# Reordering the start-up of a fused graph-attention kernel: attention-vector loads moved to the GpSimd queue, tensor-engine warm-up, row-score matmuls interleaved with the x transposes

A Trainium2 kernel in raw Bass, reviewed for correctness before it was run.

## The reference

~~~python
import numpy as np
import jax
import jax.numpy as jnp
def _softmax(x, axis=-1):
    return jax.nn.softmax(x, axis=axis)
def _gelu(x):
    return jax.nn.gelu(x, approximate=True)
def _silu(x):
    return jax.nn.silu(x)
def _sigmoid(x):
    return jax.nn.sigmoid(x)
def _layernorm(x, axis=-1, eps=1e-05):
    m = jnp.mean(x, axis=axis, keepdims=True)
    v = jnp.var(x, axis=axis, keepdims=True)
    return (x - m) / jnp.sqrt(v + eps)
def _scatter_add(tgt, idx, src, axis=0):
    return tgt.at[idx].add(src)
def _segment_sum(src, seg, n):
    return jax.ops.segment_sum(src, seg, n)
kernel_name = 'mk_adj_resnorm_d1_adj_r2_415a81'
def setup_inputs(seed: int=0):
    np.random.seed(seed)
    _w = jnp.asarray
    def _rec_inputs():
        import jax
        import jax.numpy as jnp
        _gk = jax.random.key(seed)
        x = 0.0002279 + 0.9999 * jax.random.normal(jax.random.fold_in(_gk, 1), (4096, 128), jnp.float32)
        _a = jax.random.bernoulli(jax.random.fold_in(_gk, 2), 0.00195312, (4096, 4096))
        _a = jnp.logical_or(_a, jnp.swapaxes(_a, -1, -2))
        _a = jnp.logical_or(_a, jnp.eye(4096, dtype=bool))
        adj = _a.astype(jnp.int32)
        return (x, adj)
    x, adj = _rec_inputs()
    def _L0_gnn_setup():
        import jax, jax.numpy as jnp
        import numpy as np
        N, D = (4096, 128)
        key = jax.random.key(seed)
        k1, k2, k3 = jax.random.split(key, 3)
        adj = jax.random.randint(k1, (N, N), 0, 2, dtype=jnp.int32)
        emb = jax.random.normal(k2, (N, D), dtype=jnp.float32)
        attn = jax.random.normal(k3, (2 * D, 1), dtype=jnp.float32)
        return {'adj': adj, 'emb': emb, 'attn': attn}
    _L0_gnn_all = _L0_gnn_setup()
    _L0_gnn_in = {k: v for k, v in _L0_gnn_all.items() if k in ('attn',)}
    del _L0_gnn_all
    return {'x': x, 'adj': adj, 'L0_gnn_attn': _L0_gnn_in['attn']}
def reference(x, adj, L0_gnn_attn):
    import jax
    import jax.numpy as jnp
    def _L0_gnn_ref(adj, emb, attn):
        import jax, jax.numpy as jnp
        import numpy as np
        N, D = (4096, 128)
        d = emb.shape[1]
        s_i = emb @ attn[:d]
        s_j = emb @ attn[d:]
        e = jax.nn.leaky_relu(s_i + s_j.T, negative_slope=0.2)
        neg_inf = jnp.float32(-1000000000.0)
        e = e + jnp.where(adj > 0, jnp.float32(0.0), neg_inf)
        alpha = jax.nn.softmax(e, axis=1)
        return alpha @ emb
    x = _layernorm(x + _L0_gnn_ref(adj, x, L0_gnn_attn), axis=-1)
    return x
_drawn_inputs = setup_inputs
def setup_inputs(seed=0):
    import zlib
    import numpy as np
    out = dict(_drawn_inputs(seed))
    spreads = {}
    factors = {}
    for name, (base, spread) in spreads.items():
        noise = np.random.default_rng([zlib.crc32(name.encode()), seed]).standard_normal(out[name].shape)
        drawn = base * np.exp(spread * noise) if base else spread * noise
        out[name] = jnp.asarray(drawn.astype(out[name].dtype))
    for name, factor in factors.items():
        out[name] = (out[name] * factor).astype(out[name].dtype)
    return out
~~~

## The kernel before

This version passed the check below.

~~~python
import concourse.bass as bass
from concourse import mybir
from contextlib import ExitStack
def gat_kernel(nc: bass.Bass, x: bass.AP, adj: bass.AP, attn: bass.AP, out: bass.AP):
    fp32 = mybir.dt.float32
    i32 = mybir.dt.int32
    u8 = mybir.dt.uint8
    u32 = mybir.dt.uint32
    ALU = mybir.AluOpType
    ACT = mybir.ActivationFunctionType
    X = mybir.AxisListType.X
    P = 128
    N, D = x.shape
    D1 = D + 1
    PITCH = D + 2
    Q = 4
    B = 32
    K = 4
    F = 2
    QC = F * B * K
    STRIPE = Q * QC
    STRIPES = N // STRIPE
    SC = F * K
    CHUNKS = STRIPES * SC
    TILES = N // P
    T = 8
    ROWS = T * P
    BLOCKS = N // ROWS
    H = 2
    UROWS = ROWS // H
    G = UROWS // B
    UNITS = STRIPES * H
    ADJ_SLOTS = 4
    BYTE_SLOTS = 4
    W_SLOTS = 8
    TURN_AT = [4, 7]
    HALVED = 2
    HC = HALVED * SC
    LAST = 5
    GROUP = 2
    SLOPE = 0.2
    EPS = 1e-5
    NEG_INF = -1e9
    LEAST = 1e-37
    MOST = 1e28
    BANK = 512
    RB = N // BANK
    S_J_COL = 2 * P
    S_I_BANK = [4, 5, 0, 1, 2, 3, 6, 7]
    adj_v = adj.rearrange("(u g a) (st q c) -> u st q a g c", g=G, a=B, q=Q, c=QC)
    xj_v = x.rearrange("(st q f b k) d -> q st b f (k d)", q=Q, f=F, b=B, k=K)
    xi_v = x.rearrange("(t p) d -> p t d", p=P)
    out_v = out.rearrange("(t p) d -> p t d", p=P)
    with ExitStack() as ctx:
        def sb(name, shape, dt):
            return ctx.enter_context(nc.sbuf_tensor(name, shape, dt))
        def sem(name):
            return ctx.enter_context(nc.semaphore(name))
        adj_in = sb("adj_in", [P, ADJ_SLOTS, G, QC], i32)
        mask_bytes = sb("mask_bytes", [P, BYTE_SLOTS, G, QC], u8)
        mask_t = sb("mask_t", [P, 2, F, ROWS, K], u8)
        weights = sb("weights", [P, W_SLOTS, ROWS], fp32)
        x_raw = sb("x_raw", [P, CHUNKS, D], fp32)
        xj = sb("xj", [P, CHUNKS, PITCH], fp32)
        q_row = sb("q_row", [P, N], fp32)
        prod = sb("prod", [P, CHUNKS, D], fp32)
        unused = sb("unused", [P, T, D], fp32)
        y = sb("y", [P, T, D], fp32)
        attn_i = sb("attn_i", [P, 1], fp32)
        attn_iw = sb("attn_iw", [P, P], fp32)
        attn_j = sb("attn_j", [P, D], fp32)
        ident = sb("ident", [P, P], fp32)
        ones = sb("ones", [P, P], fp32)
        s_j = sb("s_j", [P, CHUNKS], fp32)
        r_j = sb("r_j", [P, CHUNKS], fp32)
        d_j = sb("d_j", [P, CHUNKS], fp32)
        smax = sb("smax", [P, 2], fp32)
        shift = sb("shift", [P, 3], fp32)
        rden = sb("rden", [P, T], fp32)
        total = sb("total", [P, T], fp32)
        neg_mean = sb("neg_mean", [P, T], fp32)
        square_sum = sb("square_sum", [P, T], fp32)
        variance = sb("variance", [P, T], fp32)
        half = sb("half", [P, T], fp32)
        rstd = sb("rstd", [P, T], fp32)
        half_moments = sb("half_moments", [P, T, 6], fp32)
        moments = sb("moments", [P, T, 2], fp32)
        offset = sb("offset", [P, T], fp32)
        sig_bias = sb("sig_bias", [P, 1], fp32)
        worst = sb("worst", [P, T + 2], fp32)
        again = sb("again", [1, 1], i32)
        attn_col = sb("attn_col", [P, 1], fp32)
        attn_row = sb("attn_row", [P, D], fp32)
        s_i = sb("s_i", [P, TILES], fp32)
        neg_max = sb("neg_max", [P, 2], fp32)
        den = sb("den", [P, 2], fp32)
        deviation = sb("deviation", [P, 2], fp32)
        eps = sb("eps", [P, 1], fp32)
        xT_slot = W_SLOTS - N // ROWS
        xT = weights[:, xT_slot:, :].rearrange("p w i -> p (w i)")
        xi = prod
        rows = adj_in[:, :, :, :].rearrange("p s g c -> p s (g c)")
        adj_rows = rows[:, 0, :]
        scores = rows[:, 1, :].bitcast(fp32)
        leaky = rows[:, 2, :].bitcast(fp32)
        turned = rows[:, 3, :].bitcast(fp32)
        s_j_row = q_row
        banks = [ctx.enter_context(nc.psum_tensor(f"bank{i}", [P, BANK], fp32)) for i in range(8)]
        x_loaded = [sem(f"x_loaded{st}") for st in range(STRIPES)]
        attn_j_loaded = sem("attn_j_loaded")
        attn_loaded = sem("attn_loaded")
        first_half_loaded = sem("first_half_loaded")
        adj_loaded = [sem(f"adj_loaded{i}") for i in range(ADJ_SLOTS)]
        xi_loaded = sem("xi_loaded")
        y_free = sem("y_free")
        ident_zeroed = sem("ident_zeroed")
        consts_ready = sem("consts_ready")
        attn_wide = sem("attn_wide")
        xT_in_psum = sem("xT_in_psum")
        xT_ready = sem("xT_ready")
        s_i_in_psum = sem("s_i_in_psum")
        products_ready = sem("products_ready")
        s_j_ready = sem("s_j_ready")
        last_s_j_in_psum = sem("last_s_j_in_psum")
        first_bytes_ready = sem("first_bytes_ready")
        row_max_ready = sem("row_max_ready")
        max_turned = sem("max_turned")
        max_found = sem("max_found")
        max_spread = sem("max_spread")
        shift_ready = sem("shift_ready")
        factors_ready = sem("factors_ready")
        s_i_ready = sem("s_i_ready")
        q_ready = sem("q_ready")
        xj_scaled = sem("xj_scaled")
        bytes_ready = sem("bytes_ready")
        mask_ready = sem("mask_ready")
        weights_ready = sem("weights_ready")
        weights_used = sem("weights_used")
        tile_summed = sem("tile_summed")
        den_ready = sem("den_ready")
        rden_ready = sem("rden_ready")
        y_ready = sem("y_ready")
        total_ready = sem("total_ready")
        mean_ready = sem("mean_ready")
        squares_ready = sem("squares_ready")
        half_moments_ready = sem("half_moments_ready")
        moments_ready = sem("moments_ready")
        variance_ready = sem("variance_ready")
        rstd_ready = sem("rstd_ready")
        offset_ready = sem("offset_ready")
        out_ready = sem("out_ready")
        worst_ready = sem("worst_ready")
        worst_turned = sem("worst_turned")
        worst_found = sem("worst_found")
        again_ready = sem("again_ready")
        attn_again = sem("attn_again")
        wide_again = sem("wide_again")
        x_turned = sem("x_turned")
        x_turned_ready = sem("x_turned_ready")
        s_j_in_psum = sem("s_j_in_psum")
        s_j_row_ready = sem("s_j_row_ready")
        s_i_products = sem("s_i_products")
        adj_rows_free = sem("adj_rows_free")
        adj_rows_loaded = sem("adj_rows_loaded")
        score_step = sem("score_step")
        scores_ready = sem("scores_ready")
        probs_ready = sem("probs_ready")
        probs_turned = sem("probs_turned")
        turned_ready = sem("turned_ready")
        sum_ready = sem("sum_ready")
        row_step = sem("row_step")
        mean_again = sem("mean_again")
        squares_again = sem("squares_again")
        deviation_ready = sem("deviation_ready")
        scale_ready = sem("scale_ready")
        row_out_ready = sem("row_out_ready")
        row_stored = sem("row_stored")
        block = ctx.enter_context(nc.Block())
        @block.sync
        def _(sp):
            for st in range(STRIPES):
                for q in range(Q):
                    sp.dma_start(x_raw[B * q:B * (q + 1), st * SC:(st + 1) * SC, :].rearrange("b (f k) d -> b f (k d)", f=F),
                                 xj_v[q, st, :, :, :]).then_inc(x_loaded[st], 16)
                if st == 0:
                    sp.dma_start(attn_j[:], attn[D:2 * D, :].rearrange("d o -> o d").broadcast_to([P, D])
                                 ).then_inc(attn_j_loaded, 16)
            sp.dma_start(attn_i[:], attn[0:D, :]).then_inc(attn_loaded, 16)
            sp.dma_start(attn_col[:], attn[D:2 * D, :]).then_inc(attn_loaded, 16)
            def load_unit(ib, u):
                for q in range(Q):
                    sp.dma_start(adj_in[B * q:B * (q + 1), u % ADJ_SLOTS, :, :],
                                 adj_v[bass.ds(ib * H + u % H, 1), u // H, q, :, :, :].rearrange("o a g c -> (o a) g c")
                                 ).then_inc(adj_loaded[u % ADJ_SLOTS], 16)
            for g, loaded in ((slice(0, G // 2), first_half_loaded), (slice(G // 2, G), adj_loaded[0])):
                for q in range(Q):
                    sp.dma_start(adj_in[B * q:B * (q + 1), 0, g, :], adj_v[0, 0, q, :, g, :]).then_inc(loaded, 16)
            for u in range(1, ADJ_SLOTS):
                load_unit(0, u)
            for u in range(ADJ_SLOTS, UNITS):
                if u == ADJ_SLOTS:
                    sp.wait_ge(first_bytes_ready, 2)
                else:
                    sp.wait_ge(bytes_ready, u - ADJ_SLOTS)
                load_unit(0, u)
            sp.wait_ge(s_j_ready, STRIPES)
            sp.dma_start(xi[:, 0:T, :], xi_v[:, 0:T, :]).then_inc(y_free, 16)
            def load_block(ib):
                for u in range(UNITS):
                    sp.wait_ge(bytes_ready, ib * UNITS + (u - ADJ_SLOTS))
                    load_unit(ib, u)
            load_block(1)
            sp.dma_start(xi[:, T:, :], xi_v[:, T:, :]).then_inc(xi_loaded, 16)
            with sp.Fori(2, BLOCKS) as ib:
                load_block(ib)
            sp.wait_ge(again_ready, 1)
            with sp.If(sp.value_load(again[0:1, 0:1], min_val=0, max_val=1) > 0):
                sp.dma_start(attn_row[:], attn[0:D, :].rearrange("d o -> o d").broadcast_to([P, D])).then_inc(attn_again, 16)
                with sp.Fori(0, TILES) as t:
                    sp.wait_ge(adj_rows_free, t + 1)
                    sp.dma_start(adj_rows, adj[bass.ds(t * P, P), :]).then_inc(adj_rows_loaded, 16)
        @block.gpsimd
        def _(pool):
            nc.gpsimd.memset(ident[:], 0.0).then_inc(ident_zeroed, 1)
            nc.gpsimd.memset(ones[:], 1.0)
            nc.gpsimd.memset(half[:], -0.5)
            nc.gpsimd.memset(sig_bias[:], -100.0)
            nc.gpsimd.memset(eps[:], EPS)
            nc.gpsimd.memset(worst[:], 0.0).then_inc(worst_ready, 1)
            pool.wait_ge(ident_zeroed, 1)
            nc.gpsimd.affine_select(out=ident[:], in_=ident[:], compare_op=ALU.not_equal, fill=1.0, base=0,
                                    pattern=[[-1, P]], channel_multiplier=1).then_inc(consts_ready, 1)
            def statistics(call, t0, n):
                g = slice(t0, t0 + n)
                pool.wait_ge(total_ready, call + 1)
                nc.gpsimd.tensor_scalar(neg_mean[:, g], total[:, g], -1.0 / D, 0.0,
                                        ALU.mult, ALU.add).then_inc(mean_ready, 1)
                pool.wait_ge(squares_ready, call + 1)
                nc.gpsimd.tensor_scalar(variance[:, g], square_sum[:, g], 1.0 / D, EPS,
                                        ALU.mult, ALU.add).then_inc(variance_ready, 1)
                pool.wait_ge(variance_ready, call + 1)
                nc.gpsimd.tensor_tensor(rstd[:, g], variance[:, g], half[:, g], ALU.pow).then_inc(rstd_ready, 1)
                pool.wait_ge(rstd_ready, call + 1)
                nc.gpsimd.tensor_tensor(offset[:, g], neg_mean[:, g], rstd[:, g], ALU.mult).then_inc(offset_ready, 1)
            for ib in range(BLOCKS - 1):
                statistics(ib, 0, T)
            half_n = half[:, 0:GROUP]
            for g in range(T // GROUP):
                v = slice(g * GROUP, (g + 1) * GROUP)
                pool.wait_ge(moments_ready, (g + 1) * GROUP)
                nc.gpsimd.tensor_scalar(variance[:, v], moments[:, v, 1], 1.0, EPS,
                                        ALU.mult, ALU.add)
                nc.gpsimd.tensor_scalar(neg_mean[:, v], moments[:, v, 0], -1.0, 0.0,
                                        ALU.mult, ALU.add).then_inc(variance_ready, 1)
                pool.wait_ge(variance_ready, BLOCKS + g)
                nc.gpsimd.tensor_tensor(rstd[:, v], variance[:, v], half_n, ALU.pow).then_inc(rstd_ready, 1)
                pool.wait_ge(rstd_ready, BLOCKS + g)
                nc.gpsimd.tensor_tensor(offset[:, v], neg_mean[:, v], rstd[:, v], ALU.mult).then_inc(offset_ready, 1)
        @block.scalar
        def _(act):
            for m in range(CHUNKS // K):
                act.wait_ge(xT_in_psum, m + 1)
                nc.scalar.copy(xT[:, m * BANK:(m + 1) * BANK], banks[m % 4][:, :]).then_inc(xT_ready, 1)
            act.wait_ge(shift_ready, 1)
            nc.scalar.activation(d_j[:], s_j[:], ACT.Exp, bias=shift[:, 1:2], scale=SLOPE).then_inc(factors_ready, 1)
            nc.scalar.activation(r_j[:], s_j[:], ACT.Exp, bias=shift[:, 0:1], scale=1 - SLOPE)
            nc.scalar.activation(xj[:, :, D], s_j[:], ACT.Exp, bias=shift[:, 1:2], scale=SLOPE)
            q_row_v = q_row[:, :].rearrange("p (st q f b k) -> p st f k q b", q=Q, f=F, b=B, k=K)
            def s_i_piece(rb):
                act.wait_ge(s_i_in_psum, rb + 1)
                nc.scalar.activation(q_row_v[:, rb // F, rb % F, :, :, :],
                                     banks[S_I_BANK[rb]][:, :].rearrange("p (k q b) -> p k q b", k=K, q=Q),
                                     ACT.Relu, bias=shift[:, 2:3]).then_inc(s_i_ready, 1)
            def q_factors(first, last):
                nc.scalar.activation(q_row[:, first:last], q_row[:, first:last], ACT.Exp,
                                     scale=SLOPE - 1).then_inc(q_ready, 1)
            for rb in range(ROWS // BANK):
                s_i_piece(rb)
            act.wait_ge(s_i_ready, ROWS // BANK)
            for h in range(H):
                q_factors(h * UROWS, (h + 1) * UROWS)
            for rb in range(ROWS // BANK, RB):
                s_i_piece(rb)
            def to_bytes(ib, st, first=False):
                for h in range(H):
                    u = st * H + h
                    if first and u == 0:
                        continue
                    act.wait_ge(adj_loaded[u % ADJ_SLOTS], 16 * Q * (ib * (UNITS // ADJ_SLOTS) + u // ADJ_SLOTS + 1))
                    if not first:
                        act.wait_ge(mask_ready, ib * UNITS + (u - BYTE_SLOTS + 1))
                    nc.scalar.activation(mask_bytes[:, u % BYTE_SLOTS, :, :], adj_in[:, u % ADJ_SLOTS, :, :],
                                         ACT.Sigmoid, bias=sig_bias[:], scale=200.0).then_inc(bytes_ready, 1)
            def sum_rows(call, ib, t0, n):
                act.wait_ge(y_ready, ib * T + (t0 + n))
                for t in range(t0, t0 + n):
                    last = nc.scalar.activation(unused[:, t, :], y[:, t, :], ACT.Identity, accum_out=total[:, t:t + 1])
                last.then_inc(total_ready, 1)
            def sum_squares(call, t0, n):
                act.wait_ge(mean_ready, call + 1)
                for t in range(t0, t0 + n):
                    last = nc.scalar.activation(unused[:, t, :], y[:, t, :], ACT.Square, bias=neg_mean[:, t:t + 1],
                                                accum_out=square_sum[:, t:t + 1])
                last.then_inc(squares_ready, 1)
            def normalise(call, ib, t0, n):
                act.wait_ge(offset_ready, call + 1)
                for t in range(t0, t0 + n):
                    last = nc.scalar.activation(y[:, t, :], y[:, t, :], ACT.Identity, bias=offset[:, t:t + 1],
                                                scale=rstd[:, t:t + 1])
                last.then_inc(out_ready, 1)
                act.wait_ge(out_ready, call + 1)
                act.wait_ge(xi_loaded, 16)
                act.dma_start(out_v[:, bass.ds(ib * T + t0, n), :], y[:, t0:t0 + n, :]).then_inc(y_free, 16)
            to_bytes(0, 0, first=True)
            to_bytes(0, 1, first=True)
            to_bytes(0, 2)
            act.wait_ge(s_i_ready, RB)
            q_factors(ROWS, N)
            to_bytes(0, 3)
            with act.Fori(1, BLOCKS) as ib:
                to_bytes(ib, 0)
                to_bytes(ib, 1)
                sum_rows(ib - 1, ib - 1, 0, T)
                to_bytes(ib, 2)
                sum_squares(ib - 1, 0, T)
                to_bytes(ib, 3)
                normalise(ib - 1, ib - 1, 0, T)
            ib = BLOCKS - 1
            for g in range(T // GROUP):
                normalise(ib + g, ib, g * GROUP, GROUP)
            act.wait_ge(y_free, 16 * (1 + ib + T // GROUP))
            act.wait_ge(again_ready, 1)
            with act.If(act.value_load(again[0:1, 0:1], min_val=0, max_val=1) > 0):
                for m in range(TILES // 4):
                    act.wait_ge(x_turned, m + 1)
                    nc.scalar.copy(turned[:, m * BANK:(m + 1) * BANK], banks[m % 4][:, :]).then_inc(x_turned_ready, 1)
                for rb in range(RB):
                    act.wait_ge(s_j_in_psum, rb + 1)
                    nc.scalar.copy(s_j_row[:, rb * BANK:(rb + 1) * BANK], banks[rb][:, :]).then_inc(s_j_row_ready, 1)
                with act.Fori(0, TILES) as t:
                    act.wait_ge(scores_ready, t + 1)
                    nc.scalar.activation(scores, scores, ACT.Exp, bias=neg_max[:, 1:2],
                                         accum_out=den[:, 0:1]).then_inc(probs_ready, 1)
                    for m in range(CHUNKS // 4):
                        act.wait_ge(probs_turned, t * (CHUNKS // 4) + (m + 1))
                        nc.scalar.copy(turned[:, m * BANK:(m + 1) * BANK], banks[m % 4][:, :]).then_inc(turned_ready, 1)
                    act.wait_ge(mean_again, t + 1)
                    nc.scalar.activation(unused[:, 0, :], y[:, 0, :], ACT.Square, bias=neg_mean[:, 0:1],
                                         accum_out=square_sum[:, 0:1]).then_inc(squares_again, 1)
                    act.wait_ge(squares_again, t + 1)
                    nc.scalar.activation(deviation[:, 0:1], square_sum[:, 0:1], ACT.Sqrt, bias=eps[:],
                                         scale=1.0 / D).then_inc(deviation_ready, 1)
                    act.wait_ge(scale_ready, t + 1)
                    nc.scalar.activation(y[:, 1, :], y[:, 0, :], ACT.Identity, bias=offset[:, 0:1],
                                         scale=deviation[:, 1:2]).then_inc(row_out_ready, 1)
                    act.wait_ge(row_out_ready, t + 1)
                    act.dma_start(out[bass.ds(t * P, P), :], y[:, 1, :]).then_inc(row_stored, 16)
                    act.wait_ge(row_stored, 16 * t + 16)
        @block.vector
        def _(dve):
            dve.wait_ge(attn_j_loaded, 16)
            for st in range(STRIPES):
                if st < STRIPES - 1:
                    dve.wait_ge(x_loaded[st], 16 * Q)
                    c = slice(st * SC, (st + 1) * SC)
                    nc.vector.tensor_tensor(prod[:, c, :], x_raw[:, c, :], attn_j[:].unsqueeze(1).broadcast_to([P, SC, D]),
                                            ALU.mult).then_inc(products_ready, 1)
                if st >= 1:
                    c = slice((st - 1) * SC, st * SC)
                    dve.wait_ge(products_ready, st)
                    nc.vector.reduce_sum(s_j[:, c], prod[:, c, :], X).then_inc(s_j_ready, 1)
            dve.wait_ge(attn_loaded, 32)
            dve.wait_ge(consts_ready, 1)
            nc.vector.tensor_scalar(attn_iw[:], ones[:], attn_i[:], None, ALU.mult).then_inc(attn_wide, 1)
            def first_bytes(half):
                g = slice(half * G // 2, (half + 1) * G // 2)
                dve.wait_ge(adj_loaded[0] if half else first_half_loaded, 16 * Q)
                nc.vector.tensor_scalar(mask_bytes[:, 0, g, :], adj_in[:, 0, g, :], 0.0, None,
                                        ALU.is_gt).then_inc(first_bytes_ready, 1)
            first_bytes(0)
            dve.wait_ge(last_s_j_in_psum, 1)
            nc.vector.tensor_copy(s_j[:, CHUNKS - SC:CHUNKS], banks[7][:, S_J_COL:S_J_COL + SC]).then_inc(s_j_ready, 1)
            dve.wait_ge(s_j_ready, STRIPES)
            nc.vector.reduce_max(smax[:, 0:1], s_j[:], X).then_inc(row_max_ready, 1)
            dve.wait_ge(max_turned, 1)
            nc.vector.reduce_max(smax[0:1, 1:2], banks[7][0:1, 0:P], X).then_inc(max_found, 1)
            first_bytes(1)
            dve.wait_ge(max_spread, 1)
            nc.vector.tensor_scalar(shift[:, 0:1], banks[7][:, P:P + 1], SLOPE - 1, None, ALU.mult)
            nc.vector.tensor_scalar(shift[:, 1:2], banks[7][:, P:P + 1], -SLOPE, None, ALU.mult)
            nc.vector.tensor_copy(shift[:, 2:3], banks[7][:, P:P + 1]).then_inc(shift_ready, 1)
            def scale_xj(st):
                c = slice(st * SC, (st + 1) * SC)
                nc.vector.tensor_tensor(xj[:, c, 0:D], x_raw[:, c, :], d_j[:, c].unsqueeze(2).broadcast_to([P, SC, D]),
                                        ALU.mult).then_inc(xj_scaled, 1)
            def turn_unit(ib, st, h, first=False):
                u = st * H + h
                if first:
                    dve.wait_ge(first_bytes_ready, 2)
                else:
                    dve.wait_ge(bytes_ready, ib * UNITS + u)
                src = mask_bytes[:, u % BYTE_SLOTS, :, :].bitcast(u32).rearrange("p g (f w) -> p g f w", w=B)
                dst = mask_t[:, st % 2, :, :, :].rearrange("p f i k -> p f (i k)").bitcast(u32)
                nc.vector.transpose(dst[:, :, h * UROWS:(h + 1) * UROWS].rearrange("p f (g a) -> p g f a", a=B),
                                    src).then_inc(mask_ready, 1)
            def residual(ib, final=False):
                dve.wait_ge(y_free, 16 * ib + 16)
                for t in range(T):
                    if t < T - 1:
                        dve.wait_ge(tile_summed, ib * (T - 1) + (t + 1))
                    else:
                        dve.wait_ge(weights_used, ib * CHUNKS + CHUNKS)
                    nc.vector.tensor_scalar(rden[:, t:t + 1], banks[t][:, D:D1], LEAST, None, ALU.max).then_inc(den_ready, 1)
                    dve.wait_ge(den_ready, ib * T + (t + 1))
                    nc.vector.reciprocal(rden[:, t:t + 1], rden[:, t:t + 1]).then_inc(rden_ready, 1)
                    dve.wait_ge(rden_ready, ib * T + (t + 1))
                    nc.vector.scalar_tensor_tensor(y[:, t, :], banks[t][:, 0:D], rden[:, t:t + 1],
                                                   xi[:, bass.ds(ib * T + t, 1), :].rearrange("p o d -> p (o d)"),
                                                   ALU.mult, ALU.add).then_inc(y_ready, 1)
                    if final:
                        dve.wait_ge(y_ready, ib * T + (t + 1))
                        nc.vector.bn_stats(half_moments[:, t, :], y[:, t, :]).then_inc(half_moments_ready, 1)
                        dve.wait_ge(half_moments_ready, t + 1)
                        nc.vector.bn_aggr(moments[:, t, :], half_moments[:, t, :]).then_inc(moments_ready, 1)
                dve.wait_ge(worst_ready, ib + 1)
                nc.vector.tensor_tensor(worst[:, 0:T], worst[:, 0:T], rden[:], ALU.max).then_inc(worst_ready, 1)
            def weigh(ib, c, rows, first=False):
                if not first or c >= W_SLOTS:
                    dve.wait_ge(weights_used, ib * CHUNKS + (c - W_SLOTS + 1))
                nc.vector.scalar_tensor_tensor(
                    weights[:, c % W_SLOTS, rows], q_row[:, bass.ds(ib * ROWS + rows.start, rows.stop - rows.start)],
                    r_j[:, c:c + 1], mask_t[:, c // SC % 2, c % SC // K, rows, c % K],
                    ALU.max, ALU.mult).then_inc(weights_ready, 1)
            def stripe(ib, st, first=False, final=False):
                dve.wait_ge(mask_ready, ib * UNITS + (st + 1) * H)
                for s in range(SC):
                    c = st * SC + s
                    weigh(ib, c, slice(0, ROWS), first)
                    if s in TURN_AT and not (final and st == STRIPES - 1):
                        dve.wait_ge(weights_ready, ib * CHUNKS + (st * SC + HC))
                        if st + 1 < STRIPES:
                            turn_unit(ib, st + 1, TURN_AT.index(s))
                        else:
                            turn_unit(ib + 1, 0, TURN_AT.index(s))
                    if first and s == 2 and st + 1 < STRIPES:
                        scale_xj(st + 1)
                    if not first and c == W_SLOTS - LAST - 1:
                        residual(ib - 1)
            for st in range(HALVED):
                for h in range(H):
                    if st == 0:
                        turn_unit(0, 0, h, first=h == 0)
                        if h == 0:
                            dve.wait_ge(factors_ready, 1)
                            scale_xj(0)
                        dve.wait_ge(q_ready, h + 1)
                    dve.wait_ge(mask_ready, st * H + h + 1)
                    for s in range(SC):
                        if st == 0 and h == 0 and s == xT_slot:
                            dve.wait_ge(s_i_in_psum, RB)
                        weigh(0, st * SC + s, slice(h * UROWS, (h + 1) * UROWS), first=True)
                        if h == 0 and s == SC // 2:
                            scale_xj(st + 1)
                        if h == 1 and s in TURN_AT:
                            if st >= 1:
                                dve.wait_ge(weights_ready, 2 * st * SC)
                            turn_unit(0, st + 1, TURN_AT.index(s))
            for st in range(HALVED, STRIPES):
                stripe(0, st, first=True)
            dve.wait_ge(q_ready, H + 1)
            with dve.Fori(1, BLOCKS - 1) as ib:
                for st in range(STRIPES):
                    stripe(ib, st)
            for st in range(STRIPES):
                stripe(BLOCKS - 1, st, final=True)
            residual(BLOCKS - 1, final=True)
            dve.wait_ge(worst_ready, BLOCKS + 1)
            nc.vector.reduce_max(worst[:, T:T + 1], worst[:, 0:T], X).then_inc(worst_found, 1)
            dve.wait_ge(worst_turned, 1)
            nc.vector.reduce_max(worst[0:1, T + 1:T + 2], banks[0][0:1, 0:P], X).then_inc(worst_found, 1)
            dve.wait_ge(worst_found, 2)
            nc.vector.tensor_scalar(again[:], worst[0:1, T + 1:T + 2], MOST, None, ALU.is_gt).then_inc(again_ready, 1)
            dve.wait_ge(again_ready, 1)
            with dve.If(dve.value_load(again[0:1, 0:1], min_val=0, max_val=1) > 0):
                dve.wait_ge(attn_again, 16)
                nc.vector.tensor_scalar(attn_iw[:], ones[:], attn_col[:], None, ALU.mult).then_inc(wide_again, 1)
                nc.vector.tensor_tensor(leaky.rearrange("p (t d) -> p t d", t=TILES), xi[:],
                                        attn_row[:].unsqueeze(1).broadcast_to([P, TILES, D]),
                                        ALU.mult).then_inc(s_i_products, 1)
                dve.wait_ge(s_i_products, 1)
                nc.vector.reduce_sum(s_i[:], leaky.rearrange("p (t d) -> p t d", t=TILES), X).then_inc(adj_rows_free, 1)
                dve.wait_ge(adj_rows_free, 1)
                dve.wait_ge(s_j_row_ready, RB)
                with dve.Fori(0, TILES) as t:
                    nc.vector.tensor_scalar(scores, s_j_row[:], s_i[:, bass.ds(t, 1)], None, ALU.add).then_inc(score_step, 1)
                    dve.wait_ge(score_step, t * 4 + 1)
                    nc.vector.scalar_tensor_tensor(leaky, scores, SLOPE, scores, ALU.mult, ALU.max).then_inc(score_step, 1)
                    dve.wait_ge(score_step, t * 4 + 2)
                    dve.wait_ge(adj_rows_loaded, 16 * t + 16)
                    nc.vector.tensor_scalar(scores, adj_rows, 0.0, NEG_INF, ALU.is_le, ALU.mult).then_inc(adj_rows_free, 1)
                    dve.wait_ge(adj_rows_free, t + 2)
                    nc.vector.tensor_tensor(scores, scores, leaky, ALU.add).then_inc(score_step, 1)
                    dve.wait_ge(score_step, t * 4 + 3)
                    nc.vector.reduce_max(neg_max[:, 0:1], scores, X).then_inc(score_step, 1)
                    dve.wait_ge(score_step, t * 4 + 4)
                    nc.vector.tensor_scalar(neg_max[:, 1:2], neg_max[:, 0:1], -1.0, None, ALU.mult).then_inc(scores_ready, 1)
                    dve.wait_ge(sum_ready, t + 1)
                    nc.vector.reciprocal(den[:, 1:2], den[:, 0:1]).then_inc(row_step, 1)
                    dve.wait_ge(row_step, t * 4 + 1)
                    nc.vector.scalar_tensor_tensor(y[:, 0, :], banks[4][:, 0:D], den[:, 1:2],
                                                   xi[:, bass.ds(t, 1), :].rearrange("p o d -> p (o d)"),
                                                   ALU.mult, ALU.add).then_inc(row_step, 1)
                    dve.wait_ge(row_step, t * 4 + 2)
                    nc.vector.reduce_sum(total[:, 0:1], y[:, 0, :], X).then_inc(row_step, 1)
                    dve.wait_ge(row_step, t * 4 + 3)
                    nc.vector.tensor_scalar(neg_mean[:, 0:1], total[:, 0:1], -1.0 / D, None, ALU.mult).then_inc(mean_again, 1)
                    dve.wait_ge(deviation_ready, t + 1)
                    nc.vector.reciprocal(deviation[:, 1:2], deviation[:, 0:1]).then_inc(row_step, 1)
                    dve.wait_ge(row_step, t * 4 + 4)
                    nc.vector.tensor_tensor(offset[:, 0:1], neg_mean[:, 0:1], deviation[:, 1:2],
                                            ALU.mult).then_inc(scale_ready, 1)
                    dve.wait_ge(row_stored, 16 * t + 16)
        @block.tensor
        def _(pe):
            pe.wait_ge(consts_ready, 1)
            for m in range(CHUNKS // K):
                if m % F == 0:
                    pe.wait_ge(x_loaded[m // F], 16 * Q)
                if m >= 4:
                    pe.wait_ge(xT_ready, m - 3)
                for k in range(K):
                    last = nc.tensor.transpose(banks[m % 4][:, k * P:(k + 1) * P], x_raw[:, m * K + k, :], ident[:])
                last.then_inc(xT_in_psum, 1)
            def s_i_piece(rb):
                nc.tensor.matmul(banks[S_I_BANK[rb]][:, :], attn_iw[:], xT[:, rb * BANK:(rb + 1) * BANK],
                                 start=True, stop=True).then_inc(s_i_in_psum, 1)
            pe.wait_ge(attn_loaded, 32)
            pe.wait_ge(xT_ready, CHUNKS // K)
            for s in range(SC):
                c = CHUNKS - SC + s
                last = nc.tensor.matmul(banks[7][:, S_J_COL + s:S_J_COL + s + 1], xT[:, c * P:(c + 1) * P],
                                        attn_col[:], start=True, stop=True)
            last.then_inc(last_s_j_in_psum, 1)
            pe.wait_ge(attn_wide, 1)
            s_i_piece(0)
            pe.wait_ge(row_max_ready, 1)
            nc.tensor.transpose(banks[7][0:1, 0:P], smax[:, 0:1], ident[:]).then_inc(max_turned, 1)
            pe.wait_ge(max_found, 1)
            nc.tensor.matmul(banks[7][:, P:P + 1], ones[0:1, :], smax[0:1, 1:2], start=True, stop=True).then_inc(max_spread, 1)
            for rb in range(1, RB):
                if S_I_BANK[rb] == 7:
                    pe.wait_ge(shift_ready, 1)
                s_i_piece(rb)
            def product(c, t):
                return nc.tensor.matmul(banks[t][:, 0:D1], weights[:, c % W_SLOTS, t * P:(t + 1) * P],
                                        xj[:, c, 0:D1], start=(c == 0), stop=(c == CHUNKS - 1))
            def row_block(ib, first=False):
                for c in range(HC if first else 0, CHUNKS - LAST):
                    if first and c % SC == 0:
                        pe.wait_ge(xj_scaled, c // SC + 1)
                    pe.wait_ge(weights_ready, ib * CHUNKS + (HC + c + 1))
                    for t in range(T):
                        if c == 0:
                            pe.wait_ge(y_ready, (ib - 1) * T + (t + 1))
                        last = product(c, t)
                    last.then_inc(weights_used, 1)
                for t in range(T):
                    for c in range(CHUNKS - LAST, CHUNKS):
                        if t == 0:
                            pe.wait_ge(weights_ready, ib * CHUNKS + (HC + c + 1))
                        last = product(c, t)
                        if t == T - 1:
                            last.then_inc(weights_used, 1)
                    if t < T - 1:
                        last.then_inc(tile_summed, 1)
            for st in range(HALVED):
                pe.wait_ge(xj_scaled, st + 1)
                for h in range(H):
                    if st == 0:
                        pe.wait_ge(s_i_ready, RB if h else RB - 2)
                    for s in range(SC):
                        pe.wait_ge(weights_ready, (st * H + h) * SC + s + 1)
                        for t in range(h * T // H, (h + 1) * T // H):
                            last = product(st * SC + s, t)
                        if h == H - 1:
                            last.then_inc(weights_used, 1)
            row_block(0, first=True)
            with pe.Fori(1, BLOCKS) as ib:
                row_block(ib)
            pe.wait_ge(worst_found, 1)
            nc.tensor.transpose(banks[0][0:1, 0:P], worst[:, T:T + 1], ident[:]).then_inc(worst_turned, 1)
            pe.wait_ge(again_ready, 1)
            with pe.If(pe.value_load(again[0:1, 0:1], min_val=0, max_val=1) > 0):
                for m in range(TILES // 4):
                    if m >= 4:
                        pe.wait_ge(x_turned_ready, m - 3)
                    for k in range(4):
                        last = nc.tensor.transpose(banks[m % 4][:, k * P:(k + 1) * P], xi[:, m * 4 + k, :], ident[:])
                    last.then_inc(x_turned, 1)
                pe.wait_ge(x_turned_ready, TILES // 4)
                pe.wait_ge(wide_again, 1)
                for rb in range(RB):
                    nc.tensor.matmul(banks[rb][:, :], attn_iw[:], turned[:, rb * BANK:(rb + 1) * BANK],
                                     start=True, stop=True).then_inc(s_j_in_psum, 1)
                pe.wait_ge(s_j_row_ready, RB)
                with pe.Fori(0, TILES) as t:
                    pe.wait_ge(probs_ready, t + 1)
                    for m in range(CHUNKS // 4):
                        if m >= 4:
                            pe.wait_ge(turned_ready, t * (CHUNKS // 4) + (m - 3))
                        for k in range(4):
                            c = m * 4 + k
                            last = nc.tensor.transpose(banks[m % 4][:, k * P:(k + 1) * P],
                                                       scores[:, c * P:(c + 1) * P], ident[:])
                        last.then_inc(probs_turned, 1)
                    pe.wait_ge(turned_ready, t * (CHUNKS // 4) + CHUNKS // 4)
                    for c in range(CHUNKS):
                        last = nc.tensor.matmul(banks[4][:, 0:D], turned[:, c * P:(c + 1) * P], xi[:, c, :],
                                                start=(c == 0), stop=(c == CHUNKS - 1))
                    last.then_inc(sum_ready, 1)
_INS = ['x', 'adj', 'L0_gnn_attn']
def kernel(**inputs):
    import numpy as _np
    import concourse.bacc as _bacc
    from concourse import mybir as _mybir
    from concourse.bass_utils import run_bass_kernel_spmd as _run
    nc = _bacc.Bacc("TRN2", target_bir_lowering=False, num_devices=1)
    arrays, args = {}, []
    for name in _INS:
        a = _np.ascontiguousarray(inputs[name])
        arrays[f"in_{name}_dram"] = a
        args.append(nc.dram_tensor(f"in_{name}_dram", a.shape, _mybir.dt.from_np(a.dtype), kind="ExternalInput").ap())
    args.append(nc.dram_tensor("out_0_dram", (4096, 128), _mybir.dt.float32, kind="ExternalOutput").ap())
    gat_kernel(nc, *args)
    r = _run(nc, [arrays], core_ids=[0])
    return r.results[0]["out_0_dram"]
~~~

## The change

The change shortens the time before the first weighted product. The small attention-vector loads leave the sync queue, so the x and adjacency loads run back to back. Fourteen throwaway transposes warm the tensor engine, and the row-score matmuls start as soon as their slice of xT has been copied, with a new bank order that keeps the early pieces clear of the transpose banks. ScalarE and VectorE are reordered so that the work on the critical path (shift, factors, first half of q) comes before most of the byte conversion and the late score pieces.

~~~diff
--- before.py
+++ after.py
@@ -45,9 +45,10 @@
     MOST = 1e28
     BANK = 512
     RB = N // BANK
     S_J_COL = 2 * P
-    S_I_BANK = [4, 5, 0, 1, 2, 3, 6, 7]
+    S_I_BANK = [4, 5, 6, 0, 1, 2, 3, 7]
+    WARM = 14
     adj_v = adj.rearrange("(u g a) (st q c) -> u st q a g c", g=G, a=B, q=Q, c=QC)
     xj_v = x.rearrange("(st q f b k) d -> q st b f (k d)", q=Q, f=F, b=B, k=K)
     xi_v = x.rearrange("(t p) d -> p t d", p=P)
     out_v = out.rearrange("(t p) d -> p t d", p=P)
@@ -181,13 +182,8 @@
             for st in range(STRIPES):
                 for q in range(Q):
                     sp.dma_start(x_raw[B * q:B * (q + 1), st * SC:(st + 1) * SC, :].rearrange("b (f k) d -> b f (k d)", f=F),
                                  xj_v[q, st, :, :, :]).then_inc(x_loaded[st], 16)
-                if st == 0:
-                    sp.dma_start(attn_j[:], attn[D:2 * D, :].rearrange("d o -> o d").broadcast_to([P, D])
-                                 ).then_inc(attn_j_loaded, 16)
-            sp.dma_start(attn_i[:], attn[0:D, :]).then_inc(attn_loaded, 16)
-            sp.dma_start(attn_col[:], attn[D:2 * D, :]).then_inc(attn_loaded, 16)
             def load_unit(ib, u):
                 for q in range(Q):
                     sp.dma_start(adj_in[B * q:B * (q + 1), u % ADJ_SLOTS, :, :],
                                  adj_v[bass.ds(ib * H + u % H, 1), u // H, q, :, :, :].rearrange("o a g c -> (o a) g c")
@@ -221,16 +217,20 @@
                     sp.dma_start(adj_rows, adj[bass.ds(t * P, P), :]).then_inc(adj_rows_loaded, 16)
         @block.gpsimd
         def _(pool):
             nc.gpsimd.memset(ident[:], 0.0).then_inc(ident_zeroed, 1)
+            pool.dma_start(attn_j[:], attn[D:2 * D, :].rearrange("d o -> o d").broadcast_to([P, D])
+                           ).then_inc(attn_j_loaded, 16)
             nc.gpsimd.memset(ones[:], 1.0)
             nc.gpsimd.memset(half[:], -0.5)
             nc.gpsimd.memset(sig_bias[:], -100.0)
             nc.gpsimd.memset(eps[:], EPS)
             nc.gpsimd.memset(worst[:], 0.0).then_inc(worst_ready, 1)
             pool.wait_ge(ident_zeroed, 1)
             nc.gpsimd.affine_select(out=ident[:], in_=ident[:], compare_op=ALU.not_equal, fill=1.0, base=0,
                                     pattern=[[-1, P]], channel_multiplier=1).then_inc(consts_ready, 1)
+            pool.dma_start(attn_i[:], attn[0:D, :]).then_inc(attn_loaded, 16)
+            pool.dma_start(attn_col[:], attn[D:2 * D, :]).then_inc(attn_loaded, 16)
             def statistics(call, t0, n):
                 g = slice(t0, t0 + n)
                 pool.wait_ge(total_ready, call + 1)
                 nc.gpsimd.tensor_scalar(neg_mean[:, g], total[:, g], -1.0 / D, 0.0,
@@ -276,17 +276,20 @@
                                      scale=SLOPE - 1).then_inc(q_ready, 1)
             for rb in range(ROWS // BANK):
                 s_i_piece(rb)
             act.wait_ge(s_i_ready, ROWS // BANK)
-            for h in range(H):
-                q_factors(h * UROWS, (h + 1) * UROWS)
-            for rb in range(ROWS // BANK, RB):
+            q_factors(0, UROWS)
+            for rb in range(3, 7):
                 s_i_piece(rb)
+            q_factors(UROWS, ROWS)
             def to_bytes(ib, st, first=False):
                 for h in range(H):
                     u = st * H + h
                     if first and u == 0:
                         continue
+                    if first and u == 2:
+                        s_i_piece(2)
+                        s_i_piece(7)
                     act.wait_ge(adj_loaded[u % ADJ_SLOTS], 16 * Q * (ib * (UNITS // ADJ_SLOTS) + u // ADJ_SLOTS + 1))
                     if not first:
                         act.wait_ge(mask_ready, ib * UNITS + (u - BYTE_SLOTS + 1))
                     nc.scalar.activation(mask_bytes[:, u % BYTE_SLOTS, :, :], adj_in[:, u % ADJ_SLOTS, :, :],
@@ -364,28 +367,28 @@
                     dve.wait_ge(x_loaded[st], 16 * Q)
                     c = slice(st * SC, (st + 1) * SC)
                     nc.vector.tensor_tensor(prod[:, c, :], x_raw[:, c, :], attn_j[:].unsqueeze(1).broadcast_to([P, SC, D]),
                                             ALU.mult).then_inc(products_ready, 1)
-                if st >= 1:
+                if st == 0:
+                    dve.wait_ge(attn_loaded, 32)
+                    dve.wait_ge(consts_ready, 1)
+                    nc.vector.tensor_scalar(attn_iw[:], ones[:], attn_i[:], None, ALU.mult).then_inc(attn_wide, 1)
+                else:
                     c = slice((st - 1) * SC, st * SC)
                     dve.wait_ge(products_ready, st)
                     nc.vector.reduce_sum(s_j[:, c], prod[:, c, :], X).then_inc(s_j_ready, 1)
-            dve.wait_ge(attn_loaded, 32)
-            dve.wait_ge(consts_ready, 1)
-            nc.vector.tensor_scalar(attn_iw[:], ones[:], attn_i[:], None, ALU.mult).then_inc(attn_wide, 1)
             def first_bytes(half):
                 g = slice(half * G // 2, (half + 1) * G // 2)
                 dve.wait_ge(adj_loaded[0] if half else first_half_loaded, 16 * Q)
                 nc.vector.tensor_scalar(mask_bytes[:, 0, g, :], adj_in[:, 0, g, :], 0.0, None,
                                         ALU.is_gt).then_inc(first_bytes_ready, 1)
-            first_bytes(0)
             dve.wait_ge(last_s_j_in_psum, 1)
             nc.vector.tensor_copy(s_j[:, CHUNKS - SC:CHUNKS], banks[7][:, S_J_COL:S_J_COL + SC]).then_inc(s_j_ready, 1)
             dve.wait_ge(s_j_ready, STRIPES)
             nc.vector.reduce_max(smax[:, 0:1], s_j[:], X).then_inc(row_max_ready, 1)
+            first_bytes(0)
             dve.wait_ge(max_turned, 1)
             nc.vector.reduce_max(smax[0:1, 1:2], banks[7][0:1, 0:P], X).then_inc(max_found, 1)
-            first_bytes(1)
             dve.wait_ge(max_spread, 1)
             nc.vector.tensor_scalar(shift[:, 0:1], banks[7][:, P:P + 1], SLOPE - 1, None, ALU.mult)
             nc.vector.tensor_scalar(shift[:, 1:2], banks[7][:, P:P + 1], -SLOPE, None, ALU.mult)
             nc.vector.tensor_copy(shift[:, 2:3], banks[7][:, P:P + 1]).then_inc(shift_ready, 1)
@@ -448,12 +451,13 @@
                         residual(ib - 1)
             for st in range(HALVED):
                 for h in range(H):
                     if st == 0:
-                        turn_unit(0, 0, h, first=h == 0)
                         if h == 0:
                             dve.wait_ge(factors_ready, 1)
                             scale_xj(0)
+                            first_bytes(1)
+                        turn_unit(0, 0, h, first=h == 0)
                         dve.wait_ge(q_ready, h + 1)
                     dve.wait_ge(mask_ready, st * H + h + 1)
                     for s in range(SC):
                         if st == 0 and h == 0 and s == xT_slot:
@@ -522,36 +526,43 @@
                     dve.wait_ge(row_stored, 16 * t + 16)
         @block.tensor
         def _(pe):
             pe.wait_ge(consts_ready, 1)
-            for m in range(CHUNKS // K):
+            for _ in range(WARM):
+                nc.tensor.transpose(banks[7][:, 0:P], ident[:], ident[:])
+            def turn_x(m):
                 if m % F == 0:
                     pe.wait_ge(x_loaded[m // F], 16 * Q)
                 if m >= 4:
                     pe.wait_ge(xT_ready, m - 3)
                 for k in range(K):
                     last = nc.tensor.transpose(banks[m % 4][:, k * P:(k + 1) * P], x_raw[:, m * K + k, :], ident[:])
                 last.then_inc(xT_in_psum, 1)
             def s_i_piece(rb):
+                pe.wait_ge(attn_wide, 1)
+                pe.wait_ge(xT_ready, rb + 1)
                 nc.tensor.matmul(banks[S_I_BANK[rb]][:, :], attn_iw[:], xT[:, rb * BANK:(rb + 1) * BANK],
                                  start=True, stop=True).then_inc(s_i_in_psum, 1)
-            pe.wait_ge(attn_loaded, 32)
+            for m in range(CHUNKS // K):
+                turn_x(m)
+                if m in (2, 4, 5):
+                    s_i_piece((2, 4, 5).index(m))
             pe.wait_ge(xT_ready, CHUNKS // K)
             for s in range(SC):
                 c = CHUNKS - SC + s
                 last = nc.tensor.matmul(banks[7][:, S_J_COL + s:S_J_COL + s + 1], xT[:, c * P:(c + 1) * P],
                                         attn_col[:], start=True, stop=True)
             last.then_inc(last_s_j_in_psum, 1)
-            pe.wait_ge(attn_wide, 1)
-            s_i_piece(0)
+            s_i_piece(3)
             pe.wait_ge(row_max_ready, 1)
             nc.tensor.transpose(banks[7][0:1, 0:P], smax[:, 0:1], ident[:]).then_inc(max_turned, 1)
+            s_i_piece(4)
             pe.wait_ge(max_found, 1)
             nc.tensor.matmul(banks[7][:, P:P + 1], ones[0:1, :], smax[0:1, 1:2], start=True, stop=True).then_inc(max_spread, 1)
-            for rb in range(1, RB):
-                if S_I_BANK[rb] == 7:
-                    pe.wait_ge(shift_ready, 1)
-                s_i_piece(rb)
+            s_i_piece(5)
+            s_i_piece(6)
+            pe.wait_ge(shift_ready, 1)
+            s_i_piece(7)
             def product(c, t):
                 return nc.tensor.matmul(banks[t][:, 0:D1], weights[:, c % W_SLOTS, t * P:(t + 1) * P],
                                         xj[:, c, 0:D1], start=(c == 0), stop=(c == CHUNKS - 1))
             def row_block(ib, first=False):
~~~

## The check

The check is the build for the chip, then a run in the instruction-level simulator with its race detector on. The run must end, and the outputs must be finite and agree with the reference within bounds. The ways it can end:

A. it passes
B. a data race: two accesses to the same memory (SBUF, PSUM or DRAM) that nothing orders, a PSUM bank conflict among them
C. a semaphore race: a wait that different increments can meet, or an increment or clear that is not ordered with a wait and can change what the wait sees
D. deadlock or hang: instructions wait on each other for ever, whether the build finds the cycle, the simulator stops, or the run times out
E. NaN or inf turns up in an output or on the way
F. wrong values: finite, but they differ from the reference by more than the check allows
G. a read of memory that was never written or still holds another tile's data, or an access out of bounds
H. the build refuses the kernel: no space, an operand or instruction that the hardware rules do not allow, or a check of the builder such as low-precision accumulation
I. the chip stops the program with an error

## The review, before the run

**PSUM banks, the riskiest area.** `turn_x(m)` uses banks 0–3 and reuses one only after `pe.wait_ge(xT_ready, m - 3)`.
- With `S_I_BANK = [4, 5, 6, 0, 1, 2, 3, 7]`, the pieces issued inside the transpose loop are 0, 1 and 2. They land in banks 4, 5 and 6, which nothing else uses yet.
- Pieces 3–6 take banks 0–3. They follow `pe.wait_ge(xT_ready, CHUNKS // K)`, so all eight copies out of those banks are done.

Bank 7 carries five uses:
- Warm-up transposes: never read, and PE is in order.
- Last s_j columns at 256–263: DVE's copy completes before `row_max_ready`, through the `s_j_ready` wait of 4.
- The smax transpose, after `row_max_ready`.
- The spread matmul, after `max_found`.
- Piece 7, after `pe.wait_ge(shift_ready, 1)`.

While DVE reads bank 7, PE writes only banks 0, 1, 2 and 3. No two engines share a bank.

**s_i_ready against product banks.** ScalarE now reads pieces in the order 0, 1, 3, 4, 5, 6, then 2, 7.
- At count 6 the freed banks are 4, 5, 0, 1, 2, 3. PE's h=0 products (`RB - 2`) write banks 0–3, which is safe.
- At count 8 banks 6 and 7 are free as well, and h=1 writes 4–7, which is safe.
- `s_i_in_psum` still rises in PE order 0..7, so the wait for `rb + 1` names the right piece even out of order.

**q_row.** Pieces 0 and 1 together fill columns 0–1023, interleaved by f. Both q_factors halves follow `act.wait_ge(s_i_ready, ROWS // BANK)`. Pieces 3–6 write from column 1024 up, disjoint from what DVE reads. The last q_factors waits for all 8. `q_ready` still counts 1, 2, 3 in the order DVE expects.

**xT aliasing weights slots 4–7.** DVE waits `s_i_in_psum` for 8 before weighing s = 4. By then every piece and every s_j matmul has read xT. Each piece also waits `xT_ready, rb + 1` for its own 512 columns.

**Removed wait.** PE no longer waits for `attn_loaded` before reading `attn_col`. The order is now transitive: DVE waits `attn_loaded, 32`, then increments `attn_wide`, and `s_i_piece(0)` waits for that before the s_j matmuls. The earlier version already relied on transitive order: DVE reads the last x_raw stripe with only PE having waited for its load. This place deserves the least trust, but it closes.

**GpSimd DMAs.** Plain fp32 copies; neither a cast nor a transpose is involved, so the restriction of DMA transposes to the hardware queues (the Trainium skill, "DMA: Bandwidth & Descriptors") is not touched. There are about 128 short descriptors per load. `attn_loaded` gets exactly 2×16 and its only waiter wants 32. SBUF use is roughly 209 KB per partition, below the about 208 KiB left beside the descriptor scratch.

**Deadlock search.**
- `attn_wide` needs only x stripe 0, the attn loads and consts, nothing from PE.
- `first_bytes(1)` now follows `factors_ready`, which holds SP at unit 4. Units 0–3 and all of x are already issued, and the factors need neither unit 4 nor anything behind it.
- ScalarE's pieces 3–6 need PE to pass `max_found`, which DVE supplies after `first_bytes(0)`. That waits only on a load.
- Pieces 2 and 7 sit behind unit 1's bytes. They need `adj_loaded[1]` at 64 and `shift_ready`, and neither depends on PE's h=1 products.
- DVE's s = 4 wait needs piece 7, which precedes every product on PE.

**Bytes and masks.** `turn_unit(0, 0, 0, first=True)` still waits for `first_bytes_ready` 2, now directly after the second half. Units 1–3 give `bytes_ready` 1–3 as before, and later counts are unchanged.

**DVE prologue.** The `else` branch keeps the reductions for st 1–3. With the PSUM copy, `s_j_ready` reaches 4, and xi overwrites prod only after that.

**Numerics.** The same matmuls and activations run on the same operands. Warm-up reads `ident` after `consts_ready`, and its result is overwritten or ignored.

Chances: A 90, B 4, C 1, D 2, E 0.5, F 1, G 0.5, H 1, I 0.

Forecast: A

## The result

The version passed the check.

## Which parts matter

Each of these was run through the same check:

- the change without its part at lines 225 to 284 (from `nc.gpsimd.memset(ones[:], 1.0)`) of the kernel before: deadlocked ("DeadlockException: Deadlock detected! / simulate(): machine quiescent with 29 timeline(s) still parked — deadlock: /   core 0 I-1564: parked on SemWait { wait: SyncWait { sync_type: semaphore, id: 115, ant_name: Some("attn_wide"), wait_mode: sem_ge_imm, wait_value: Some(1), wait_reg: None }, receive_overhead_ns: 12 }")
- the change without its part at lines 526 to 553 (from `for m in range(CHUNKS // K):`) of the kernel before: passed the check

## Why

The version passed with the race detector on, so the detector reported no unordered access or wait in what ran. What supplies each order is read from the code. The two reduced runs settle less.

**Product banks against late score reads.** The unchanged line `pe.wait_ge(s_i_ready, RB if h else RB - 2)` ties a count to a set of banks. At h=0 the PE writes banks 0–3 once six pieces have been read.
- ScalarE now reads pieces 0, 1, then `for rb in range(3, 7):`, then 2 and 7.
- With `S_I_BANK = [4, 5, 6, 0, 1, 2, 3, 7]`, the first six occupy banks 4, 5, 0, 1, 2, 3. The two deferred ones occupy banks 6 and 7, which the h=1 products reach only at count 8.

A small slip would be the new bank list with reads in the order 0 to 7. Count 6 would then leave piece 6 unread in bank 3, and a product could overwrite it. That is not run: the reduced version that brings back the old ScalarE loop over the pieces also lacked loads, and it deadlocked first.

**Score pieces inside the transpose loop.** Pieces 0–2 go to banks 4–6, while `turn_x` uses only banks 0–3. Pieces 3–6 go to banks 0–3 after `pe.wait_ge(xT_ready, CHUNKS // K)`, when all eight copies are done. Each piece waits `pe.wait_ge(xT_ready, rb + 1)` for its own columns. The old bank list would have put piece 2 into bank 0 in the middle of the loop (not run).

**Bank 7.** In turn it holds the warm-up, the s_j columns, the turned maximum, the spread maximum and piece 7. The waits on `row_max_ready`, `max_found` and `shift_ready` each follow the DVE read of what stood there before. The pieces slipped between them use banks 0–3.

**attn_col without a direct wait.** PE dropped its own wait on `attn_loaded`. In code order DVE does `dve.wait_ge(attn_loaded, 32)`, then increments `attn_wide`; PE waits for `attn_wide` in `s_i_piece(0)`, ahead of the s_j matmuls. With the PE part left out, the old explicit wait returns, and that version passes too. So both orders hold, and the warm-up and interleaving there are not needed for correctness.

**The moved loads.** The sync queue no longer issues them, so another queue must; here it is the GpSimd queue. In the run without lines 225 to 284, that removal stayed and nothing issued the `attn_i` and `attn_col` loads. The DVE wait comes first in the chain: `dve.wait_ge(attn_loaded, 32)` stands ahead of the instruction that increments `attn_wide`. PE, the only engine that waits on `attn_wide`, then parked there, as the tool message shows. The `attn_j` insertion sits at the edge of that range. If it went too, DVE stopped earlier, at `attn_j_loaded`; the message does not say which.

**DVE order.** `turn_unit(0, 0, 0, first=True)` waits for `first_bytes_ready` 2, and `first_bytes(1)` moved later. The change also moves the call behind it. Left in its old place, DVE would wait for an increment that only its own later code supplies (not run).

**xT in weight slots 4–7.** DVE waits `s_i_in_psum` for 8 at `s == xT_slot`. PE increments in program order, and the s_j matmuls precede piece 3, so every reader of xT has finished.

The evidence does not test the ScalarE order, the DVE moves or the bank list one at a time.

## On a chip

The pass does not show that the start-up becomes faster on a chip. The Trainium skill, "TensorE: Matmul & The Clock Gate", reports that transposes do not count as array activity the way matmuls do, so fourteen warm-up transposes may not raise the clock. "SBUF — State Buffer" says descriptor generation on GpSimd stalls while VectorE holds the shared port in a two-port mode, which could delay the moved loads.

## The review in hindsight

The forecast was right. The deciding step was to pair counts with banks: "At count 6 the freed banks are 4, 5, 0, 1, 2, 3", set against the unchanged `RB - 2` wait, with banks 6 and 7 left for count 8. That is where the new bank list and the new ScalarE order had to agree.

The review gave least trust to the dropped `attn_loaded` wait and closed it through `attn_wide`. The full version passes without the direct wait, and the run with the old PE part passes with it, so that reading stands. Its line that `attn_loaded` gets "exactly 2×16" names increments that the first reduced run lacks; in that run PE is parked on `attn_wide`.

The deadlock search also covered the moved `first_bytes(1)`, and the paragraph on bytes and masks covered the `turn_unit` call behind it. No real flaw shows in the steps that carried the forecast.

## What to carry to other kernels

When the order of PSUM readers changes, recompute for every counted wait which banks that count now frees; a number that stays the same in the code may stand for another set. When loads move to another queue, check that each semaphore still gets its full count from some engine: here, with the sync-queue loads gone and the range holding their GpSimd replacements left out, the run deadlocked. Before dropping a direct wait because another engine has already waited, check that this engine signals after its wait and that the reading engine waits for that signal ahead of its read.
